# A change to a kernel

A Trainium2 kernel in raw Bass. Each change is traced through the code before it is run; then its result is given, and at the end why.

## The inputs

From the reference program:

~~~python
kernel_name = 'mk_conv_preact_d4_conv_nchw64_r2_539ff7'
~~~

The reference program's inputs, by name, type and shape:

~~~text
x: float32 [8, 32, 128, 128]
L0_conv_sigma: float32 []
L1_conv_proj_weight: float32 [32, 288]
L1_conv_proj_bias: float32 [32]
L1_conv_bn_gamma: float32 [32]
L1_conv_bn_beta: float32 [32]
L1_conv_scale_w: float32 [32, 32]
L1_conv_scale_b: float32 [32]
L2_conv_w_off: float32 [18, 32, 3, 3]
L2_conv_b_off: float32 [18]
L2_conv_gn_off_g: float32 [18]
L2_conv_gn_off_b: float32 [18]
L2_conv_w_dsc: float32 [32, 32, 9, 1]
L2_conv_b_dsc: float32 [32]
L2_conv_gn_g: float32 [32]
L2_conv_gn_b: float32 [32]
L3_conv_weight: float32 [32, 32, 3, 3]
L3_conv_bias: float32 [32]
L3_conv_offset_w: float32 [18, 32, 3, 3]
L3_conv_offset_b: float32 [18]
L3_conv_mod_w: float32 [9, 32, 3, 3]
L3_conv_mod_b: float32 [9]
~~~

## The kernel

This version passes the check below. Parts that the changes do not touch are left out, as marked.

~~~python
from contextlib import ExitStack
import concourse.bass as bass
from concourse import mybir
F32 = mybir.dt.float32
I32 = mybir.dt.int32
U32 = mybir.dt.uint32
ALU = mybir.AluOpType
ACT = mybir.ActivationFunctionType
AX = mybir.AxisListType
B, C, H, W = 8, 32, 128, 128
P = 128
GI = P // C
NG = B // GI
PX = H * W
BANK = 512
GN_EPS = 1e-5
class Space:
# ... lines 18 to 21 left out
    def sb(self, name, shape, dt=F32):
        return self.ctx.enter_context(self.nc.sbuf_tensor(f"{self.tag}_{name}", shape, dt))
    def ps(self, name, shape=(P, BANK), dt=F32):
        return self.ctx.enter_context(self.nc.psum_tensor(f"{self.tag}_{name}", list(shape), dt))
    def sem(self, name):
        self.sems.append(self.nc.alloc_semaphore(f"{self.tag}_{name}"))
        return self.sems[-1]
# ... lines 29 to 41 left out
SNAKE_TAPS = (0, 8, 1, 7, 2, 6, 3, 5)
# ... lines 43 to 50 left out
OFFS = GI * 18 + GI
def blur(nc, x, sigma, x1):
    NB = 16
    CH = B * C // NB
    COLS = NB * W
    Q = COLS // BANK
# ... lines 57 to 60 left out
    with ExitStack() as ctx:
# ... lines 62 to 69 left out
        half = s.sb("half", [P, Q, BANK])
# ... lines 71 to 73 left out
        term = s.sb("term", [P, P])
        sg = s.sb("sigma", [P, 1])
# ... lines 76 to 107 left out
        def _(sp):
            sp.dma_start(sg[:, :], bass.AP(tensor=sigma.tensor, offset=0, ap=[[0, P], [1, 1]])).then_inc(sigma_in, 16)
# ... lines 110 to 118 left out
        def _(pool):
# ... lines 120 to 123 left out
            def norm(t, slot, first):
                pool.wait_ge(rstd_ready, t + 1)
                pool.tensor_tensor(cen[slot][:, :, :], cen[slot][:, :, :], rstd[:, :].unsqueeze(2).to_broadcast((P, NB, W)),
                                   ALU.mult).then_inc(normed, 1)
            in_pairs(pool, CH, norm)
        @block.scalar
        def _(act):
            act.wait_ge(exp_in, 1)
            act.activation(g[:, :], ax2[:, :], ACT.Exp, scale=-0.5).then_inc(exp_done, 1)
            def store(t, slot):
                act.wait_ge(x1_ready, t + 1)
                act.dma_start(x1_v[:, bass.ds(t * NB, NB), :], xs[slot][:, :, :]).then_inc(stored[slot], 16)
            def chunk(t, slot, first):
# ... lines 137 to 143 left out
                act.activation(std[:, :], p_stat[:, 1, 0:NB], ACT.Sqrt, bias=eps[:, :]).then_inc(std_ready, 1)
                for q in range(Q):
# ... lines 146 to 148 left out
                    act.activation(half[:, q, :], p_half[q % 2][:, :], ACT.Copy).then_inc(half_copied, 1)
# ... lines 150 to 152 left out
        def _(dve):
# ... lines 154 to 167 left out
            dve.tensor_tensor(ax2[:, :], ax[:, :], ax[:, :], ALU.mult).then_inc(exp_in, 1)
# ... lines 169 to 186 left out
            def chunk(t, slot, first):
# ... lines 188 to 190 left out
                dve.tensor_reduce(rowsum[:, :], xs[slot][:, :, :], AX.X, ALU.add).then_inc(rowsum_ready, 1)
# ... lines 192 to 194 left out
                dve.tensor_tensor(cen[slot][:, :, :], xs[slot][:, :, :],
                                  p_stat[:, 0, 0:NB].unsqueeze(2).to_broadcast((P, NB, W)), ALU.subtract).then_inc(centred, 1)
                dve.wait_ge(squared, t + 1)
                dve.tensor_reduce(sqsum[:, :], squares[:, :, :], AX.X, ALU.add).then_inc(sqsum_ready, 1)
# ... lines 199 to 236 left out
class Kept:
    VECTORS = ['L1_conv_proj_bias', 'L1_conv_bn_gamma', 'L1_conv_bn_beta', 'L1_conv_scale_b', 'L2_conv_b_off',
               'L2_conv_gn_off_g', 'L2_conv_gn_off_b', 'L2_conv_b_dsc', 'L2_conv_gn_g', 'L2_conv_gn_b', 'L3_conv_bias']
    N_PAR = len(VECTORS) + 1
# ... lines 241 to 252 left out
        self.w_dsc = s.sb("w_dsc", [P, 9, P])
# ... lines 254 to 267 left out
def make_weights(nc, a, k):
# ... lines 269 to 271 left out
    with ExitStack() as ctx:
# ... lines 273 to 275 left out
        rows = s.sb("rows", [k.N_PAR, GI, 32])
# ... lines 277 to 287 left out
        def _(pool):
            pool.memset(rows[:, :, :], 0.0).then_inc(cleared, 1)
# ... lines 290 to 292 left out
        def _(sp):
            sp.dma_start(k.const[:, :], a["const"]).then_inc(const_in, 16)
            sp.wait_ge(cleared, 1)
            for i, name in enumerate(k.VECTORS + ['L3_conv_offset_b']):
                n = a[name].shape[0]
                sp.dma_start(rows[i:i + 1, :, 0:n], bass.AP(tensor=a[name].tensor, offset=0, ap=[[0, 1], [0, GI], [1, n]])).then_inc(rows_in, 16)
            sp.dma_start(rows[k.N_PAR - 1:k.N_PAR, :, 18:27],
                         bass.AP(tensor=a['L3_conv_mod_b'].tensor, offset=0, ap=[[0, 1], [0, GI], [1, 9]])).then_inc(rows_in, 16)
# ... lines 301 to 307 left out
        def _(dve):
# ... lines 309 to 313 left out
            dve.wait_ge(nat_in, 16 * GI * sum(len(j[1]) for j in jobs))
# ... lines 315 to 320 left out
        def _(pe):
            pe.wait_ge(const_in, 16)
            pe.wait_ge(rows_in, 16 * (k.N_PAR + 1))
            pe.transpose(tr[0][:, 0:k.N_PAR], rows[:, :, :].rearrange("v b o -> v (b o)"), k.ident[0:k.N_PAR, 0:k.N_PAR]).then_inc(turned, 1)
            pe.wait_ge(blocks, 2)
            for i, (n, t0, nt) in enumerate(turns, 1):
# ... lines 327 to 332 left out
        def _(act):
            act.wait_ge(turned, 1)
            act.activation(k.par[:, :], tr[0][:, 0:k.N_PAR], ACT.Copy).then_inc(copied, 1)
            for i, (n, t0, nt) in enumerate(turns, 1):
                act.wait_ge(turned, i + 1)
                act.activation(jobs[n][0][:, t0:t0 + nt, :].rearrange("p t o -> p (t o)"), tr[i % 4][:, 0:nt * P],
                               ACT.Copy).then_inc(copied, 1)
PAD = 4
HP = H + 2 * PAD
def gate_conv(nc, k, x1, g):
# ... lines 343 to 345 left out
    UR = BANK // W
    NU = H // UR
    with ExitStack() as ctx:
        s = Space(nc, ctx, f"gateconv{g}")
        xg = s.sb("x", [P, H, W])
        xn = s.sb("xn", [P, H + 2, W + 2])
# ... lines 352 to 354 left out
        hid = [s.sb(f"hid{i}", [P, BANK]) for i in range(2)]
# ... lines 356 to 373 left out
        def _(dve):
# ... lines 375 to 387 left out
            dve.scalar_tensor_tensor(k.norm1[:, g, 1:2], mv[:, 0:1], -1.0, k.norm1[:, g, 0:1], ALU.mult, ALU.mult).then_inc(coef_ready, 1)
            dve.wait_ge(normed, 1)
            dve.tensor_copy(xn[:, 1:H + 1, 0:1], xn[:, 1:H + 1, W:W + 1])
            link(dve.tensor_copy(xn[:, 1:H + 1, W + 1:W + 2], xn[:, 1:H + 1, 1:2]))
            dve.tensor_copy(xn[:, 0, :], xn[:, H, :])
            dve.tensor_copy(xn[:, H + 1, :], xn[:, 1, :]).then_inc(padded, 1)
            def stats(u, slot, first):
                dve.wait_ge(hid_ready, u + 1)
                dve.bn_stats(hst[:, bass.ds(u, 1), :].rearrange("p u s -> p (u s)"), hid[slot][:, :]).then_inc(hid_used, 1)
# ... lines 397 to 400 left out
        def _(act):
            act.wait_ge(var_ready, 1)
            act.activation(std[:, :], mv[:, 1:2], ACT.Sqrt, bias=k.eps[:, :]).then_inc(std_ready, 1)
            act.wait_ge(coef_ready, 1)
            act.activation(xn[:, 1:H + 1, 1:W + 1], xg[:, :, :], ACT.Identity, bias=k.norm1[:, g, 1:2],
                           scale=k.norm1[:, g, 0:1]).then_inc(normed, 1)
            def silu(u, slot, first):
# ... lines 408 to 410 left out
                act.activation(hid[slot][:, :], acc[slot][:, :], ACT.Silu, bias=k.vec('L1_conv_proj_bias')).then_inc(hid_ready, 1)
            in_pairs(act, NU, silu)
        @block.tensor
        def _(pe):
            pe.wait_ge(padded, 1)
            def conv(u, slot, first):
                if not first:
                    pe.wait_ge(hid_ready, u - 1)
                for t in range(9):
                    dy, dx = divmod(t, 3)
                    ins = pe.matmul(acc[slot][:, :], k.w_gate[:, t, :], xn[:, bass.ds(u * UR + dy, UR), dx:dx + W],
# ... lines 422 to 424 left out
def gate_scale(nc, k):
    with ExitStack() as ctx:
# ... lines 427 to 454 left out
        def _(act):
            act.wait_ge(var_in, 1)
            act.activation(std[:, :], mu[:, :], ACT.Sqrt, bias=k.eps[:, :], scale=1.0 / NG).then_inc(std_ready, 1)
            act.wait_ge(logits_ready, 1)
            act.activation(sig[:, :], p_log[:, 0:NG], ACT.Sigmoid, bias=k.vec('L1_conv_scale_b')).then_inc(sig_ready, 1)
        @block.vector
        def _(dve):
# ... lines 462 to 467 left out
            link(dve.tensor_reduce(mu[:, :], p_mean[:, 0:NG], AX.X, ALU.add))
            link(dve.tensor_scalar(mu[:, :], mu[:, :], 1.0 / NG, None, ALU.mult))
            link(dve.tensor_scalar(d[:, :], k.hidden[:, :, 0], mu[:, :], None, ALU.subtract))
            link(dve.tensor_tensor(e[:, :], d[:, :], d[:, :], ALU.mult))
            dve.tensor_tensor(e[:, :], e[:, :], k.hidden[:, :, 1], ALU.add).then_inc(spread_in, 1)
            dve.wait_ge(spread_ready, 1)
            dve.tensor_reduce(mu[:, :], p_var[:, 0:NG], AX.X, ALU.add).then_inc(var_in, 1)
            dve.wait_ge(std_ready, 1)
            link(dve.reciprocal(std[:, :], std[:, :]))
            link(dve.tensor_tensor(std[:, :], std[:, :], k.vec('L1_conv_bn_gamma'), ALU.mult))
            dve.tensor_scalar(pooled[:, :], d[:, :], std[:, :], k.vec('L1_conv_bn_beta'), ALU.mult, ALU.add).then_inc(pooled_ready, 1)
            dve.wait_ge(sig_ready, 1)
            link(dve.tensor_scalar(sig[:, :], sig[:, :], 0.1, None, ALU.add))
            dve.tensor_tensor(k.gate[:, :, :], k.norm1[:, :, :], sig[:, :].unsqueeze(2).to_broadcast((P, NG, 2)), ALU.mult)
def residual(nc, k, base, inner, func, scale, bias, result, xn, g):
    base_v, result_v = (t.rearrange("(g b) c h w -> g (b c) h w", g=NG)[g] for t in (base, result))
    UR = 8
    NU = H // UR
    HALF = UR // 2
    with ExitStack() as ctx:
# ... lines 488 to 505 left out
        def _(sp):
            for u in range(NU):
                if inner is not None:
# ... lines 509 to 513 left out
        def _(pool):
            for r in (PAD - 1, PAD + H):
                pool.memset(xn[:, r, PAD - 1:PAD + W + 1], 0.0)
            for c in (PAD - 1, PAD + W):
                pool.memset(xn[:, PAD:PAD + H, c:c + 1], 0.0)
# ... lines 519 to 523 left out
        def _(act):
            for u in range(NU):
                if inner is not None:
# ... lines 527 to 533 left out
                act.activation(act_out[u % 2][:, :, :], src, func, bias=bias, scale=scale).then_inc(act_ready, 1)
            act.wait_ge(var_ready, 1)
            act.activation(std[:, :], mv[:, 1:2], ACT.Sqrt, bias=k.eps[:, :]).then_inc(std_ready, 1)
            act.wait_ge(coef_ready, 1)
            act.activation(xn[:, PAD:PAD + H, PAD:PAD + W], xg[:, :, :], ACT.Identity, bias=coef[:, 1:2], scale=coef[:, 0:1])
        @block.vector
        def _(dve):
# ... lines 541 to 544 left out
                dve.wait_ge(chain, n[0])
            for u in range(NU):
                dve.wait_ge(loaded[u], 16)
                dve.wait_ge(act_ready, u + 1)
                v = xg[:, u * UR:(u + 1) * UR, :]
                dve.tensor_tensor(v, v, act_out[u % 2][:, :, :], ALU.add).then_inc(sum_ready, 1)
                dve.wait_ge(sum_ready, u + 1)
                for i in range(2):
                    ins = dve.bn_stats(st[:, 2 * u + i, :], xg[:, u * UR + i * HALF:u * UR + (i + 1) * HALF, :].rearrange("p h w -> p (h w)"))
            link(ins)
            dve.bn_aggr(mv[:, :], st[:, :, :].rearrange("p u s -> p (u s)")).then_inc(var_ready, 1)
# ... lines 556 to 561 stand in the diff
    TR = 8
    NT = H // TR
    with ExitStack() as ctx:
        s = Space(nc, ctx, f"snakeoff{g}")
        raw = s.sb("raw", [P, H, W])
        tanh = [s.sb(f"tanh{i}", [P, TR, W]) for i in range(2)]
        st = s.sb("stats", [P, NU, 6])
        mv = s.sb("mean_var", [P, 2])
        gm = s.sb("group_mean", [P, 1])
        d = s.sb("d", [P, 1])
        e = s.sb("e", [P, 1])
# ... lines 573 to 577 left out
        p_off = [s.ps(f"off{i}", [P, TR, 32]) for i in range(2)]
# ... lines 579 to 593 left out
        def _(pe):
            def conv(u, slot, first):
                if not first:
                    pe.wait_ge(raw_ready, u - 1)
                for t in range(9):
                    dy, dx = divmod(t, 3)
                    ins = pe.matmul(acc[slot][:, :], k.w_off2[:, t, :],
                                    xn[:, bass.ds(u * UR + (PAD - 1 + dy), UR), PAD - 1 + dx:PAD - 1 + dx + W],
# ... lines 602 to 617 left out
        def _(act):
            def evacuate(u, slot, first):
                act.wait_ge(conv_done, u + 1)
                act.activation(raw[:, bass.ds(u * UR, UR), :].rearrange("p h w -> p (h w)"), acc[slot][:, :], ACT.Identity,
                               bias=k.vec('L2_conv_b_off')).then_inc(raw_ready, 1)
            in_pairs(act, NU, evacuate)
            act.wait_ge(var_ready, 1)
            act.activation(std[:, :], p_var[:, 0:1], ACT.Sqrt, bias=k.eps[:, :]).then_inc(std_ready, 1)
            act.wait_ge(coef_ready, 1)
            def squash(t, slot, first):
                if not first:
                    act.wait_ge(sums_ready, t - 1)
                act.activation(tanh[slot][:, :, :], raw[:, bass.ds(t * TR, TR), :], ACT.Tanh, bias=coef[:, 1:2],
                               scale=coef[:, 0:1]).then_inc(tanh_ready, 1)
            in_pairs(act, NT, squash)
        @block.vector
        def _(dve):
# ... lines 635 to 639 left out
            def stats(u, slot, first):
                dve.wait_ge(raw_ready, u + 1)
                dve.bn_stats(st[:, bass.ds(u, 1), :].rearrange("p u s -> p (u s)"),
                             raw[:, bass.ds(u * UR, UR), :].rearrange("p h w -> p (h w)")).then_inc(stats_done, 1)
# ... lines 644 to 650 left out
            link(dve.tensor_tensor(d[:, :], d[:, :], d[:, :], ALU.mult))
            dve.tensor_tensor(e[:, :], d[:, :], mv[:, 1:2], ALU.add).then_inc(var_in, 1)
            dve.wait_ge(std_ready, 1)
            link(dve.reciprocal(std[:, :], std[:, :]))
            link(dve.tensor_tensor(coef[:, 0:1], std[:, :], k.vec('L2_conv_gn_off_g'), ALU.mult))
            link(dve.tensor_tensor(d[:, :], gm[:, :], coef[:, 0:1], ALU.mult))
            dve.tensor_tensor(coef[:, 1:2], k.vec('L2_conv_gn_off_b'), d[:, :], ALU.subtract).then_inc(coef_ready, 1)
            def keep(t, slot, first):
                dve.wait_ge(sums_ready, t + 1)
                dve.tensor_copy(off[:, bass.ds(t * TR, TR), :], p_off[slot][:, :, :]).then_inc(off_ready, 1)
            in_pairs(dve, NT, keep)
def snake(nc, k, xn, off, pre, g):
    UR = 8
    NU = H // UR
    COLS = UR * W
    REACH = [abs(t - 4) for t in SNAKE_TAPS]
# ... lines 667 to 684 stand in the diff
        diff = s.sb("diff", [P, DR, HP])
        dk = [s.sb(f"dk{i}", [P, DR, P]) for i in range(2)]
# ... lines 687 to 692 stand in the diff
        mv = s.sb("mean_var", [P, 2])
        gm = s.sb("group_mean", [P, 1])
        d = s.sb("d", [P, 1])
        e = s.sb("e", [P, 1])
        std = s.sb("std", [P, 1])
        p_d = [s.ps(f"d{i}") for i in range(2)]
        p_t = [s.ps(f"t{i}", [P, COLS]) for i in range(2)]
        p_o = s.ps("o", [P, COLS])
# ... lines 701 to 707 stand in the diff
        v_used = s.sem("v_used")
        p_ready = s.sem("p_ready")
        p_used = s.sem("p_used")
        t_ready = s.sem("t_ready")
        t_copied = s.sem("t_copied")
        w_done = s.sem("w_done")
        out_ready = s.sem("out_ready")
        out_copied = s.sem("out_copied")
        ob_stats = s.sem("ob_stats")
        stored = s.sem("stored")
        mean_in = s.sem("mean_in")
# ... lines 719 to 723 left out
        def units(eng, body):
            body(0, True, False)
            with eng.Fori(1, NU - 1) as u:
# ... lines 727 to 729 left out
        def _(sp):
            def store(u, first, last):
                sp.wait_ge(out_copied, u + 1)
                sp.dma_start(pre[:, bass.ds(u * UR, UR), :].rearrange("p h w -> p (h w)"), ob[:, :]).then_inc(stored, 16)
# ... lines 734 to 736 left out
        def _(pe):
            def turn_d(u, q, first):
                tap, n = SNAKE_TAPS[q], REACH[q]
                if q == 0:
                    pe.wait_ge(diff_ready, u + 1)
                for i, (r0, nr) in enumerate(GROUPS[q]):
                    G = first_g[q] + i
                    if not (first and G < 2):
                        pe.wait_ge(dk_copied, u * NG_ + (G - 1))
                    for r in range(nr):
                        ins = pe.transpose(p_d[G % 2][:, r * P:(r + 1) * P], diff[:, 4 - n + r0 + r, tap:tap + W], k.ident)
                    ins.then_inc(turned, 1)
# ... lines 749 to 776 stand in the diff
                    ins = pe.matmul(p_o[:, half * BANK:(half + 1) * BANK], k.w_dsc[:, SNAKE_TAPS[q], :],
                                    tk[q % 2][:, half * BANK:(half + 1) * BANK], start=False, stop=(q == NS - 1))
                ins.then_inc(w_done, 1)
            pe.wait_ge(padded, 1)
            turn_d(0, 0, True)
            def unit(u, first, last):
                for q in range(NS):
                    if q < NS - 1:
                        turn_d(u, q + 1, first)
                    elif not last:
                        turn_d(u + 1, 0, False)
                    add_products(u, q, first)
# ... lines 789 to 795 stand in the diff
            weigh(NU - 1, NS - 1)
            pe.wait_ge(mean_in, 1)
            pe.matmul(p_d[0][:, 0:1], k.quad_mean, mv[:, 0:1], start=True, stop=True).then_inc(mean_ready, 1)
            pe.wait_ge(var_in, 1)
            pe.matmul(p_d[1][:, 0:1], k.quad_mean, e[:, :], start=True, stop=True).then_inc(var_ready, 1)
        @block.scalar
        def _(act):
            def copy_d(u, q, first):
                if not (first and q < 2):
                    if q >= 2:
                        v, p = u * NV + first_v[q - 1], u * NP_ + first_p[q - 1]
                    else:
                        v, p = (u - 1) * NV + (first_v + [NV])[q + NS - 1], (u - 1) * NP_ + (first_p + [NP_])[q + NS - 1]
                    act.wait_ge(v_ready, v)
                    act.wait_ge(p_ready, p)
                for i, (r0, nr) in enumerate(GROUPS[q]):
                    G = first_g[q] + i
# ... lines 813 to 831 stand in the diff
                    if q < NS - 1:
# ... lines 833 to 839 stand in the diff
                        else:
                            copy_out_loop(u)
            def copy_out_loop(u):
                act.wait_ge(w_done, u * NS)
                act.wait_ge(stored, (u - 1) * 16)
                act.wait_ge(ob_stats, u - 1)
                act.activation(ob[:, :], p_o[:, :], ACT.Identity, bias=k.vec('L2_conv_b_dsc')).then_inc(out_copied, 1)
            units(act, unit)
# ... lines 848 to 875 stand in the diff
            n = [0]
            def link(ins):
                n[0] += 1
                ins.then_inc(chain, 1)
                dve.wait_ge(chain, n[0])
            dve.tensor_copy(xn[:, 0:PAD, PAD:PAD + W], xn[:, PAD:PAD + 1, PAD:PAD + W].to_broadcast((P, PAD, W)))
            link(dve.tensor_copy(xn[:, PAD + H:HP, PAD:PAD + W], xn[:, PAD + H - 1:PAD + H, PAD:PAD + W].to_broadcast((P, PAD, W))))
            dve.tensor_copy(xn[:, :, 0:PAD], xn[:, :, PAD:PAD + 1].to_broadcast((P, HP, PAD)))
            dve.tensor_copy(xn[:, :, PAD + W:HP], xn[:, :, PAD + W - 1:PAD + W].to_broadcast((P, HP, PAD))).then_inc(padded, 1)
            dve.wait_ge(padded, 1)
            def differences(u):
# ... lines 887 to 906 stand in the diff
                clips(u, slot)
                dve.wait_ge(clip_ready, u + 1)
                for q in range(NS):
                    if q == NS - 1 and not last:
                        dve.wait_ge(turned, u * NG_ + NG_)
# ... lines 912 to 924 stand in the diff
                unit(i * 2, 0, False)
# ... lines 926 to 931 stand in the diff
            dve.wait_ge(mean_in, 1)
            dve.wait_ge(mean_ready, 1)
            link(dve.tensor_copy(gm[:, :], p_d[0][:, 0:1]))
            link(dve.tensor_tensor(d[:, :], mv[:, 0:1], gm[:, :], ALU.subtract))
            link(dve.tensor_tensor(d[:, :], d[:, :], d[:, :], ALU.mult))
            dve.tensor_tensor(e[:, :], d[:, :], mv[:, 1:2], ALU.add).then_inc(var_in, 1)
            dve.wait_ge(std_ready, 1)
            link(dve.reciprocal(std[:, :], std[:, :]))
            link(dve.tensor_tensor(k.snake_gn[:, 0:1], std[:, :], k.vec('L2_conv_gn_g'), ALU.mult))
            link(dve.tensor_tensor(d[:, :], gm[:, :], k.snake_gn[:, 0:1], ALU.mult))
            dve.tensor_tensor(k.snake_gn[:, 1:2], k.vec('L2_conv_gn_b'), d[:, :], ALU.subtract)
def dcn_offsets(nc, k, xn, offs, g):
    UR = 8
    NU = H // UR
    K2 = 9
    with ExitStack() as ctx:
# ... lines 948 to 956 left out
        p_t = [s.ps(f"t{i}", [P, UR, GI, 32]) for i in range(2)]
# ... lines 958 to 969 left out
        def _(pe):
            def turn_back(u, slot, first):
# ... lines 972 to 974 left out
                for r in range(UR):
                    ins = pe.transpose(p_t[slot][:, r, :, :].rearrange("p b o -> p (b o)"), cm[slot][:, r, :], k.ident)
                ins.then_inc(turned, 1)
            def conv(u, slot, first):
                if not first:
                    pe.wait_ge(cm_ready, u - 1)
                for half in range(2):
                    for t in range(9):
                        dy, dx = divmod(t, 3)
                        ins = pe.matmul(acc[slot][:, half * BANK:(half + 1) * BANK], k.w_off3[:, t, :],
                                        xn[:, bass.ds(u * UR + (4 * half + PAD - 1 + dy), 4), PAD - 1 + dx:PAD - 1 + dx + W],
# ... lines 986 to 1003 left out
        def _(act):
            def bias(u, slot, first):
# ... lines 1006 to 1008 left out
                act.activation(cm[slot][:, :, :].rearrange("p h w -> p (h w)"), acc[slot][:, :], ACT.Identity, bias=k.bias3).then_inc(cm_ready, 1)
            def sigmoid(u, slot, first):
# ... lines 1011 to 1013 left out
                act.activation(sig[slot][:, :, :, :], p_t[slot][:, :, :, 18:27], ACT.Sigmoid).then_inc(sig_ready, 1)
            bias(0, 0, True)
            bias(1, 1, True)
            sigmoid(0, 0, True)
            bias(2, 0, False)
            sigmoid(1, 1, True)
            bias(3, 1, False)
            with act.Fori(2, NU // 2) as i:
                sigmoid(i * 2 - 2, 0, False)
                bias(i * 2, 0, False)
                sigmoid(i * 2 - 1, 1, False)
                bias(i * 2 + 1, 1, False)
# ... lines 1026 to 1028 left out
        def _(dve):
            def unit(u, slot, first):
                dve.wait_ge(sig_ready, u + 1)
                o = p_t[slot][:, :, :, 0:18]
                dve.tensor_reduce(msum[slot][:, :, :], sig[slot][:, :, :, :], AX.X, ALU.add).then_inc(msum_ready, 1)
                dve.tensor_reduce(far[:, bass.ds(u, 1)], o, AX.XYZ, ALU.max, apply_absolute_value=True)
# ... lines 1035 to 1038 left out
                dve.tensor_scalar(keep[slot][:, :, GI * 18:OFFS], msum[slot][:, :, :], 1.0 / K2, None, ALU.mult).then_inc(keep_ready, 1)
# ... lines 1040 to 1047 left out
        def _(sp):
            def store(u, slot, first):
                sp.wait_ge(keep_ready, u + 1)
                sp.dma_start(offs[bass.ds(u * UR, UR), :, :].rearrange("h w f -> w h f"), keep[slot][:, :, :]).then_inc(stored[slot], 16)
# ... lines 1052 to 1054 left out
def dcn_gather(nc, k, xn, offs, table, x3, out, g):
    x3_v, out_v = (t.rearrange("(g b) c h w -> g (b c) h w", g=NG)[g] for t in (x3, out))
    table_v = table.rearrange("(b h w) c -> b w h c", b=GI, h=H)
    UR = 4
    NU = H // UR
    with ExitStack() as ctx:
# ... lines 1061 to 1069 left out
        def rows(eng, n, body):
            body(0, True)
            with eng.Fori(1, n) as u:
                body(u, False)
        @block.scalar
        def _(act):
            def stage(u, first):
                if not first:
                    act.wait_ge(turned, u)
                act.activation(win[:, :, :], xn[:, bass.ds(u * UR + PAD, UR), PAD:PAD + W], ACT.Copy).then_inc(win_ready, 1)
            rows(act, NU, stage)
        @block.tensor
        def _(pe):
# ... lines 1083 to 1089 left out
            rows(pe, NU, turn_rows)
        @block.vector
        def _(dve):
# ... lines 1093 to 1097 left out
            rows(dve, NU, copy)
        @block.sync
        def _(sp):
            def store(u, first):
                sp.wait_ge(tb_ready, u + 1)
                for b in range(GI):
                    sp.dma_start(table_v[b, :, bass.ds(u * UR, UR), :], tb[:, :, b * C:(b + 1) * C]).then_inc(stored, 16)
            rows(sp, NU, store)
# ... lines 1106 to 1108 left out
def gather_rows(nc, k, offs, table, x3_v, out_v, tag, h0, n_rows):
    K2 = 9
    with ExitStack() as ctx:
        s = Space(nc, ctx, f"gather{tag}")
        off = s.sb("off", [P, OFFS])
# ... lines 1114 to 1129 left out
        near = [s.sb(f"near{i}", [P, 4, GI, C]) for i in range(3)]
        prod = s.sb("prod", [P, 4, GI, C])
        half = s.sb("half", [P, 2, P])
        samp = [s.sb(f"samp{i}", [P, P]) for i in range(2)]
        tk = [s.sb(f"tk{i}", [P, P]) for i in range(2)]
        p_t = [s.ps(f"t{i}") for i in range(2)]
        p_o = s.ps("o")
# ... lines 1137 to 1146 left out
        w_done = s.sem("w_done")
# ... lines 1148 to 1153 left out
        def rows(eng, body):
            body(0, True)
            with eng.Fori(1, n_rows) as h:
                body(h, False)
        @block.sync
        def _(sp):
            def load(h, first):
                if not first:
                    sp.wait_ge(index_ready, h)
                sp.dma_start(off[:, :], offs[bass.ds(h + h0, 1), :, :].rearrange("h w f -> (h w) f")).then_inc(loaded, 16)
                if not first:
                    sp.wait_ge(ob_ready, h)
                sp.dma_start(xr[:, :], x3_v[:, bass.ds(h + h0, 1), :].rearrange("p h w -> p (h w)")).then_inc(x3_loaded, 16)
                sp.wait_ge(ob_ready, h + 1)
                sp.dma_start(out_v[:, bass.ds(h + h0, 1), :].rearrange("p h w -> p (h w)"), ob[:, :]).then_inc(stored, 16)
# ... lines 1169 to 1188 left out
        def _(dve):
            dve.wait_ge(iota_done, 2)
            dve.memset(row[:, :], float(h0)).then_inc(chain, 1)
# ... lines 1192 to 1235 left out
            def row_of(h, first):
# ... lines 1237 to 1240 left out
                for t in range(K2):
# ... lines 1242 to 1247 left out
                    dve.tensor_tensor(half[:, :, :].rearrange("p s (b c) -> p s b c", b=GI), prod[:, 0:2, :, :], prod[:, 2:4, :, :],
                                      ALU.add).then_inc(half_ready, 1)
# ... lines 1250 to 1254 left out
                    dve.tensor_tensor(samp[t % 2][:, :], half[:, 0, :], half[:, 1, :], ALU.add).then_inc(samp_ready, 1)
                dve.wait_ge(w_done, h * K2 + K2)
# ... lines 1257 to 1259 left out
                dve.scalar_tensor_tensor(ob[:, :], p_o[:, 0:W], k.vec('L3_conv_bias'), xr[:, :], ALU.add, ALU.add).then_inc(ob_ready, 1)
            rows(dve, row_of)
        @block.tensor
        def _(pe):
            def row_of(h, first):
                for t in range(K2):
# ... lines 1266 to 1270 left out
                    pe.transpose(p_t[t % 2][:, 0:P], samp[t % 2][:, :], k.ident).then_inc(turned, 1)
# ... lines 1272 to 1274 left out
                    pe.matmul(p_o[:, 0:W], k.w_dcn[:, t, :], tk[t % 2][:, :], start=(t == 0), stop=(t == K2 - 1)).then_inc(w_done, 1)
            rows(pe, row_of)
        @block.scalar
        def _(act):
            def row_of(h, first):
                for t in range(K2):
                    act.wait_ge(turned, h * K2 + (t + 1))
                    if t == 0 and not first:
                        act.wait_ge(w_done, h * K2)
                    elif t >= 2 or not first:
                        act.wait_ge(w_done, h * K2 + (t - 1))
                    act.activation(tk[t % 2][:, :], p_t[t % 2][:, 0:P], ACT.Copy).then_inc(tk_ready, 1)
            rows(act, row_of)
def dcn_dense(nc, k, xn, offs, x3, out, g):
    x3_v, out_v = (t.rearrange("(g b) c h w -> g (b c) h w", g=NG)[g] for t in (x3, out))
    UR = 8
    NU = H // UR
    COLS = UR * W
    K2 = 9
    HB = UR * GI
    WR = UR + 2
    GROUPS = [(i, min(4, 3 * WR - i)) for i in range(0, 3 * WR, 4)]
    NG_ = len(GROUPS)
    ON_POOL = [(0, 1), (2,)]
    ON_DVE = [(3, 4), (5,), (6,), (7,), (8,)]
    MV, MP = len(ON_DVE), len(ON_POOL)
    NV, NP_ = MV * K2, MP * K2
    RV, RP = 3, 2
    PAIRS_V, PAIRS_P = sum(len(x) == 2 for x in ON_DVE), sum(len(x) == 2 for x in ON_POOL)
    assert NG_ % 2 == 0 and NV % RV == 0 and NP_ % RP == 0
    with ExitStack() as ctx:
# ... lines 1306 to 1308 left out
        off = [s.sb(f"off{i}", [P, UR, OFFS]) for i in range(2)]
# ... lines 1310 to 1312 left out
        prod_v = [s.sb(f"prod_v{i}", [P, UR, P]) for i in range(RV)]
        prod_p = [s.sb(f"prod_p{i}", [P, UR, P]) for i in range(RP)]
        more_v = s.sb("more_v", [P, UR, P])
        more_p = s.sb("more_p", [P, UR, P])
        tk = [s.sb(f"tk{i}", [P, COLS]) for i in range(2)]
        xr = s.sb("x3", [P, COLS])
        p_w = [s.ps(f"w{i}") for i in range(2)]
        p_t = [s.ps(f"t{i}", [P, COLS]) for i in range(2)]
        p_o = s.ps("o", [P, COLS])
# ... lines 1322 to 1328 left out
        v_pair = s.sem("v_pair")
        p_pair = s.sem("p_pair")
        v_ready = s.sem("v_ready")
        v_used = s.sem("v_used")
        p_ready = s.sem("p_ready")
        p_used = s.sem("p_used")
        t_copied = s.sem("t_copied")
        w_done = s.sem("w_done")
# ... lines 1337 to 1341 left out
        def _(sp):
            def unit(u, slot, first, last):
                if not first:
                    sp.wait_ge(weights_ready, u - 1)
                sp.dma_start(off[slot][:, :, :], offs[bass.ds(u * UR, UR), :, :].rearrange("h w f -> w h f")).then_inc(off_in[slot], 16)
                if not (first and slot == 0):
                    finish(u - 1)
                sp.dma_start(xr[:, :], x3_v[:, bass.ds(u * UR, UR), :].rearrange("p h w -> p (h w)")).then_inc(x3_in, 16)
            def finish(u):
                sp.wait_ge(out_done, u + 1)
                sp.dma_start(out_v[:, bass.ds(u * UR, UR), :].rearrange("p h w -> p (h w)"), xr[:, :]).then_inc(stored, 16)
# ... lines 1353 to 1356 left out
        def _(act):
            def stage(u):
                act.activation(win[:, :, :], xn[:, bass.ds(u * UR + (PAD - 1), WR), PAD - 1:PAD + W + 1], ACT.Copy).then_inc(win_ready, 1)
            def copy_rows(u, slot, i):
                act.wait_ge(turned, u * NG_ + (i + 1))
                r0, nr = GROUPS[i]
                act.activation(xw[slot][:, r0:r0 + nr, :].rearrange("p r c -> p (r c)"), p_w[i % 2][:, 0:nr * P], ACT.Copy).then_inc(xw_copied, 1)
# ... lines 1364 to 1366 left out
            def unit(u, slot, first, last):
                if not last:
                    act.wait_ge(turned, u * NG_ + NG_)
                    stage(u + 1)
                    if not (first and slot == 0):
                        act.wait_ge(v_ready, u * NV)
                        act.wait_ge(p_ready, u * NP_)
                for t in range(K2):
                    if t < NG_ and not last:
                        copy_rows(u + 1, 1 - slot, t)
                    act.wait_ge(v_used, u * NV + (t + 1) * MV)
                    act.wait_ge(p_used, u * NP_ + (t + 1) * MP)
                    if not (first and slot == 0 and t < 2):
                        act.wait_ge(w_done, u * K2 + (t - 1))
                    ts = (slot + t) % 2
                    act.activation(tk[ts][:, :], p_t[ts][:, :], ACT.Copy).then_inc(t_copied, 1)
            in_pairs_last(act, NU, unit)
        @block.tensor
        def _(pe):
            def turn_rows(u, i, first):
# ... lines 1387 to 1389 left out
                if not (first and i < 2):
                    pe.wait_ge(xw_copied, u * NG_ + (i - 1))
# ... lines 1392 to 1395 left out
            def weigh(u, t, ts, first):
                pe.wait_ge(t_copied, u * K2 + (t + 1))
# ... lines 1398 to 1402 left out
                ins.then_inc(w_done, 1)
            for i in range(NG_):
                turn_rows(0, i, True)
            def unit(u, slot, first, last):
                for t in range(K2):
# ... lines 1408 to 1410 left out
                    if not (first and slot == 0 and t < 2):
                        pe.wait_ge(t_copied, u * K2 + (t - 1))
                    at, total = 0, MV + MP
                    for m_all, n0, ring, ready, used in ((MV, t * MV, prod_v, v_ready, v_used), (MP, t * MP, prod_p, p_ready, p_used)):
                        for m in range(m_all):
                            pe.wait_ge(ready, u * (m_all * K2) + (n0 + m + 1))
# ... lines 1417 to 1419 left out
                            ins.then_inc(used, 1)
# ... lines 1421 to 1428 left out
        def multiply(eng, u, slot, t, groups, n0, per, ring, more, ready, pair, pairs, used, fresh):
            p0 = 0
            for m, terms in enumerate(groups):
                N = n0 + m
                if not (fresh and N < len(ring)):
                    eng.wait_ge(used, u * per + (N - len(ring) + 1))
                for i, d in enumerate(terms):
                    dy, dx = divmod(d, 3)
                    rows = xw[slot][:, dx * WR + dy:dx * WR + dy + UR, :].rearrange("p r (b c) -> p (r b) c", b=GI)
                    f = weight[:, t, d, :].unsqueeze(2).to_broadcast((P, HB, C))
                    o = (ring[N % len(ring)] if i == 0 else more)[:, :, :]
                    ins = eng.tensor_tensor(o.rearrange("p r (b c) -> p (r b) c", b=GI), rows, f, ALU.mult)
                if len(terms) == 2:
                    p0 += 1
                    ins.then_inc(pair, 1)
                    eng.wait_ge(pair, u * (pairs * K2) + (t * pairs + p0))
                    o = ring[N % len(ring)][:, :, :]
                    ins = eng.tensor_tensor(o, o, more[:, :, :], ALU.add)
                ins.then_inc(ready, 1)
        @block.gpsimd
        def _(pool):
            def unit(u, slot, first, last):
                pool.wait_ge(weights_ready, u + 1)
                pool.wait_ge(xw_copied, u * NG_ + NG_)
# ... lines 1453 to 1456 left out
        def _(dve):
# ... lines 1458 to 1477 left out
            def make_weights_(u, slot, fresh):
                if not fresh:
                    dve.wait_ge(p_ready, u * NP_)
                    dve.wait_ge(v_ready, u * NV)
# ... lines 1482 to 1485 left out
            def finish(u):
                dve.wait_ge(w_done, u * K2 + K2)
                dve.wait_ge(x3_in, u * 16 + 16)
                dve.scalar_tensor_tensor(xr[:, :], p_o[:, :], k.vec('L3_conv_bias'), xr[:, :], ALU.add, ALU.add).then_inc(out_done, 1)
            make_hats(0, 0)
            def unit(u, slot, first, last):
                fresh = first and slot == 0
                make_weights_(u, slot, fresh)
                dve.wait_ge(weights_ready, u + 1)
                dve.wait_ge(xw_copied, u * NG_ + NG_)
# ... lines 1496 to 1503 left out
def build(nc, a, out):
# ... lines 1505 to 1510 left out
    with ExitStack() as ctx:
# ... lines 1512 to 1517 left out
        xn = ctx.enter_context(nc.sbuf_tensor("xn", [P, HP, HP], F32))
        for g in range(NG):
            residual(nc, k, x1, None, ACT.Silu, k.gate[:, g, 0:1], k.gate[:, g, 1:2], x2, xn, g)
            with nc.sbuf_tensor(f"snake_off{g}", [P, H, 32], F32) as off:
# ... lines 1522 to 1539 left out
        for slot, tap in enumerate(SNAKE_TAPS):
# ... lines 1541 to 1560 left out
~~~

## The check

Each version is built for the chip and then run in the instruction-level simulator with its race detector on. The run must end, and the outputs must be finite and agree with the reference within bounds. A version can fail by a data race, a semaphore race, a deadlock, NaN or inf, wrong values, a read of memory that it has not written, or a refusal by the build. The simulator fills memory that was never written with NaN and refuses most reads of bytes that still belong to an earlier tile. The race detector takes semaphore waits and drains, with what follows from them, as order. Queue order serves between TensorE's matmuls and transposes, except in the row-tile case below; on another engine it does not order a compute instruction's write after an earlier compute instruction's read, whatever the distance. It also counts as data races, when nothing orders them, two engines on one PSUM bank and 32-partition quadrant, reads included; two matmuls from different row tiles of one tiling mode into one bank and quadrant; and two Pool instructions in which different Q7 cores both read or both write the same 16 partitions, the cores being counted from each operand's start partition. A wait on an engine's compute instruction covers its earlier compute instructions. Most reads of SBUF or PSUM bytes last written under another tensor's name are refused, padding included.

## Change 1, to the kernel above

~~~diff
--- before.py
+++ after.py
@@ -556,6 +556,23 @@
             dve.wait_ge(std_ready, 1)
             link(dve.reciprocal(coef[:, 0:1], std[:, :]))
             dve.scalar_tensor_tensor(coef[:, 1:2], mv[:, 0:1], -1.0, coef[:, 0:1], ALU.mult, ALU.mult).then_inc(coef_ready, 1)
+def schedule(groups):
+    steps, ready, late = [], {}, None
+    for m, terms in enumerate(groups):
+        for i, term in enumerate(terms):
+            steps.append((True, m, i, term))
+            if len(terms) == 1:
+                ready[m] = len(ready)
+            if late is not None:
+                steps.append((False, late, 0, None))
+                ready[late] = len(ready)
+                late = None
+        if len(terms) == 2:
+            late = m
+    if late is not None:
+        steps.append((False, late, 0, None))
+        ready[late] = len(ready)
+    return steps, ready
 def snake_offsets(nc, k, xn, off, g):
     UR = BANK // W
     NU = H // UR
@@ -667,18 +684,20 @@
     NS = len(SNAKE_TAPS)
     DR = UR + 7
     GROUPS = [[(r, min(4, UR - 1 + 2 * n - r)) for r in range(0, UR - 1 + 2 * n, 4)] for n in REACH]
-    ON_POOL = [2, 2, 2, 2, 2, 1, 1, 0]
-    ON_DVE = [2 * n - m for n, m in zip(REACH, ON_POOL)]
-    NV, NP_, NG_ = sum(ON_DVE), sum(ON_POOL), sum(len(x) for x in GROUPS)
+    POOL_TERMS = {4: [((0, 0), (1, 0)), ((0, 1),)], 3: [((0, 0), (1, 0)), ((0, 1),)], 2: [((0, 0),)], 1: [((0, 0),)]}
+    DVE_TERMS = {4: [((1, 1), (0, 2)), ((1, 2), (0, 3)), ((1, 3),)], 3: [((1, 1), (0, 2)), ((1, 2),)],
+                 2: [((1, 0), (0, 1)), ((1, 1),)], 1: [((1, 0),)]}
+    ON_POOL = [POOL_TERMS[n] for n in REACH]
+    ON_DVE = [DVE_TERMS[n] for n in REACH]
+    for n in REACH:
+        assert sorted(sum(POOL_TERMS[n] + DVE_TERMS[n], ())) == [(sg, j) for sg in (0, 1) for j in range(n)]
+    NV, NP_, NG_ = (sum(len(x) for x in y) for y in (ON_DVE, ON_POOL, GROUPS))
+    PAIRS_V, PAIRS_P = (sum(len(m) == 2 for x in y for m in x) for y in (ON_DVE, ON_POOL))
     RV, RP = 4, 2
     assert NV % RV == 0 and NP_ % RP == 0 and NG_ % 2 == 0
-    first_v = [sum(ON_DVE[:q]) for q in range(NS)]
-    first_p = [sum(ON_POOL[:q]) for q in range(NS)]
+    first_v = [sum(len(x) for x in ON_DVE[:q]) for q in range(NS)]
+    first_p = [sum(len(x) for x in ON_POOL[:q]) for q in range(NS)]
     first_g = [sum(len(x) for x in GROUPS[:q]) for q in range(NS)]
-    def terms(q):
-        n = REACH[q]
-        order = [(sg, j) for j in range(n) for sg in (0, 1)]
-        return order[:ON_POOL[q]], order[ON_POOL[q]:]
     BASE_J = [0, 8, 14, 18]
     with ExitStack() as ctx:
         s = Space(nc, ctx, f"snake{g}")
@@ -687,6 +706,10 @@
         clip = [s.sb(f"clip{i}", [P, 2, 20, UR, GI]) for i in range(2)]
         prod_v = [s.sb(f"prod_v{i}", [P, UR, P]) for i in range(RV)]
         prod_p = [s.sb(f"prod_p{i}", [P, UR, P]) for i in range(RP)]
+        more_v = [s.sb(f"more_v{i}", [P, UR, P]) for i in range(2)]
+        more_p = [s.sb(f"more_p{i}", [P, UR, P]) for i in range(2)]
+        relu = s.sb("relu", [P, 2, 20, UR, GI])
+        minus = s.sb("minus", [P, 4])
         tk = [s.sb(f"tk{i}", [P, COLS]) for i in range(2)]
         ob = s.sb("ob", [P, COLS])
         st = s.sb("stats", [P, 2 * NU, 6])
@@ -701,7 +724,11 @@
         chain = s.sem("vector_chain")
         padded = s.sem("padded")
         diff_ready = s.sem("diff_ready")
+        minus_ready = s.sem("minus_ready")
+        relu_ready = s.sem("relu_ready")
         clip_ready = s.sem("clip_ready")
+        v_pair = s.sem("v_pair")
+        p_pair = s.sem("p_pair")
         turned = s.sem("turned")
         dk_copied = s.sem("dk_copied")
         v_ready = s.sem("v_ready")
@@ -749,28 +776,22 @@
             def add_products(u, q, first):
                 if not (first and q < 2):
                     pe.wait_ge(t_copied, u * NS + (q - 1))
-                pool_terms, dve_terms = terms(q)
-                total = 2 * REACH[q]
-                at = 0
-                for engine, n_terms, n0, ring, ready, used in (("v", len(dve_terms), first_v[q], prod_v, v_ready, v_used),
-                                                               ("p", len(pool_terms), first_p[q], prod_p, p_ready, p_used)):
-                    per = NV if engine == "v" else NP_
-                    for m in range(n_terms):
+                at, total = 0, len(ON_DVE[q]) + len(ON_POOL[q])
+                for groups, n0, per, ring, ready, used in ((ON_DVE[q], first_v[q], NV, prod_v, v_ready, v_used),
+                                                           (ON_POOL[q], first_p[q], NP_, prod_p, p_ready, p_used)):
+                    for m in range(len(groups)):
                         pe.wait_ge(ready, u * per + (n0 + m + 1))
                         for r in range(UR):
                             ins = pe.matmul(p_t[q % 2][:, r * W:(r + 1) * W], ring[(n0 + m) % len(ring)][:, r, :], k.ident,
-                                            start=(at == 0 and r % 4 == 0), stop=(at == total - 1 and r % 4 == 3), is_transpose=True,
-                                            skip_group_check=False)
+                                            start=(at == 0 and r % 4 == 0), stop=(at == total - 1 and r % 4 == 3), is_transpose=True)
                         ins.then_inc(used, 1)
                         at += 1
-                return ins
-            def middle_taps(u, first):
+            def middle_tap(u, first):
                 if not first:
                     pe.wait_ge(out_copied, u)
                 for half in range(2):
-                    for t in range(9):
-                        pe.matmul(p_o[:, half * BANK:(half + 1) * BANK], k.w_dsc[:, t, :],
-                                  xn[:, bass.ds(u * UR + (PAD + 4 * half), 4), t:t + W], start=(t == 0), stop=False)
+                    pe.matmul(p_o[:, half * BANK:(half + 1) * BANK], k.w_dsc[:, 4, :],
+                              xn[:, bass.ds(u * UR + (PAD + 4 * half), 4), 4:4 + W], start=True, stop=False)
             def weigh(u, q):
                 pe.wait_ge(t_copied, u * NS + (q + 1))
                 for half in range(2):
@@ -789,7 +810,7 @@
                     if q == 0 and not first:
                         weigh(u - 1, NS - 1)
                     if q == 1:
-                        middle_taps(u, first)
+                        middle_tap(u, first)
                     if q > 0:
                         weigh(u, q - 1)
             units(pe, unit)
@@ -813,19 +834,24 @@
                     act.wait_ge(turned, u * NG_ + (G + 1))
                     act.activation(dk[q % 2][:, r0:r0 + nr, :].rearrange("p r c -> p (r c)"), p_d[G % 2][:, 0:nr * P],
                                    ACT.Copy).then_inc(dk_copied, 1)
-            def copy_t(u, q, first):
-                m = q + 1
-                act.wait_ge(v_used, u * NV + (first_v + [NV])[q + 1])
-                act.wait_ge(p_used, u * NP_ + (first_p + [NP_])[q + 1])
-                if not (first and q < 2):
-                    act.wait_ge(w_done, u * NS + (q - 1))
-                act.activation(tk[q % 2][:, :], p_t[q % 2][:, :], ACT.Copy).then_inc(t_copied, 1)
+            def relus(u, first):
+                if not first:
+                    act.wait_ge(clip_ready, u)
+                for sg in range(2):
+                    for j in range(4):
+                        w = 2 * (4 - j)
+                        ins = act.activation(relu[:, sg, BASE_J[j]:BASE_J[j] + w, :, :],
+                                             off[:, bass.ds(u * UR, UR), 0:w * GI].rearrange("p r (s b) -> p s r b", b=GI),
+                                             ACT.Relu, bias=minus[:, j:j + 1], scale=1.0 if sg == 0 else -1.0)
+                ins.then_inc(relu_ready, 1)
             def copy_out(u, first):
                 act.wait_ge(w_done, u * NS + NS)
                 if not first:
                     act.wait_ge(stored, u * 16)
                     act.wait_ge(ob_stats, u)
                 act.activation(ob[:, :], p_o[:, :], ACT.Identity, bias=k.vec('L2_conv_b_dsc')).then_inc(out_copied, 1)
+            act.wait_ge(minus_ready, 4)
+            relus(0, True)
             copy_d(0, 0, True)
             def unit(u, first, last):
                 for q in range(NS):
@@ -833,7 +859,8 @@
                         copy_d(u, q + 1, first)
                     elif not last:
                         copy_d(u + 1, 0, False)
-                    copy_t(u, q, first)
+                    if q == 1 and not last:
+                        relus(u + 1, False)
                     if q == 0 and not first:
                         if last:
                             copy_out(u - 1, False)
@@ -848,28 +875,45 @@
             copy_out(NU - 1, False)
             act.wait_ge(var_ready, 1)
             act.activation(std[:, :], p_d[1][:, 0:1], ACT.Sqrt, bias=k.eps[:, :]).then_inc(std_ready, 1)
-        def product(eng, out_ap, slot, q, sg, j, on_vector):
+        def multiply(eng, u, slot, q, groups, n0, per, ring, more, ready, pair, pairs, pairs0, used, fresh, between):
             n = REACH[q]
-            r = n + j if sg == 0 else n - 1 - j
-            rows = dk[q % 2][:, r:r + UR, :].rearrange("p r (b c) -> p (r b) c", b=GI)
-            f = clip[slot][:, sg, BASE_J[j] + q, :, :].rearrange("p r b -> p (r b)").unsqueeze(2).to_broadcast((P, UR * GI, C))
-            o = out_ap[:, :, :].rearrange("p r (b c) -> p (r b) c", b=GI)
-            if on_vector and j:
-                return eng.scalar_tensor_tensor(o, f, float(-j if sg == 0 else j), rows, ALU.add, ALU.mult)
-            return eng.tensor_tensor(o, f, rows, ALU.mult)
+            steps, number = schedule(groups)
+            p0 = 0
+            for at, (is_product, m, i, term) in enumerate(steps):
+                if at == (len(steps) + 1) // 2:
+                    between()
+                N = n0 + number[m]
+                place = ring[N % len(ring)]
+                if not is_product:
+                    eng.wait_ge(pair, u * pairs + (pairs0 + p0))
+                    eng.tensor_tensor(place[:, :, :], place[:, :, :], more[(pairs0 + p0) % 2][:, :, :], ALU.add).then_inc(ready, 1)
+                    continue
+                if i == 0 and not (fresh and N < len(ring)):
+                    eng.wait_ge(used, u * per + (N - len(ring) + 1))
+                if i == 1:
+                    p0 += 1
+                sg, j = term
+                r = n + j if sg == 0 else n - 1 - j
+                rows = dk[q % 2][:, r:r + UR, :].rearrange("p r (b c) -> p (r b) c", b=GI)
+                f = clip[slot][:, sg, BASE_J[j] + q, :, :].rearrange("p r b -> p (r b)").unsqueeze(2).to_broadcast((P, UR * GI, C))
+                o = (place if i == 0 else more[(pairs0 + p0) % 2])[:, :, :].rearrange("p r (b c) -> p (r b) c", b=GI)
+                ins = eng.tensor_tensor(o, f, rows, ALU.mult)
+                if i == 1:
+                    ins.then_inc(pair, 1)
+                elif len(groups[m]) == 1:
+                    ins.then_inc(ready, 1)
+            if len(steps) == 1:
+                between()
+        def pairs_before(groups, q):
+            return sum(len(m) == 2 for x in groups[:q] for m in x)
         @block.gpsimd
         def _(pool):
             def unit(u, slot, first):
                 pool.wait_ge(clip_ready, u + 1)
                 for q in range(NS):
-                    for m, (sg, j) in enumerate(terms(q)[0]):
-                        assert j == 0
-                        N = first_p[q] + m
-                        if m == 0:
-                            pool.wait_ge(dk_copied, u * NG_ + first_g[q] + len(GROUPS[q]))
-                        if not (first and slot == 0 and N < RP):
-                            pool.wait_ge(p_used, u * NP_ + (N - RP + 1))
-                        product(pool, prod_p[N % RP], slot, q, sg, j, False).then_inc(p_ready, 1)
+                    pool.wait_ge(dk_copied, u * NG_ + (first_g[q] + len(GROUPS[q])))
+                    multiply(pool, u, slot, q, ON_POOL[q], first_p[q], NP_, prod_p, more_p, p_ready, p_pair, PAIRS_P,
+                             pairs_before(ON_POOL, q), p_used, first and slot == 0, lambda: None)
             in_pairs(pool, NU, unit)
         @block.vector
         def _(dve):
@@ -887,20 +931,29 @@
                 dve.tensor_tensor(diff[:, :, :], xn[:, bass.ds(u * UR + 1, DR), :], xn[:, bass.ds(u * UR, DR), :],
                                   ALU.subtract).then_inc(diff_ready, 1)
             def clips(u, slot):
+                dve.wait_ge(relu_ready, u + 1)
                 for sg in range(2):
-                    for j in range(4):
-                        w = 2 * (4 - j)
-                        lo, hi = (float(j), float(j + 1)) if sg == 0 else (float(-j - 1), float(-j))
-                        ins = dve.tensor_scalar(clip[slot][:, sg, BASE_J[j]:BASE_J[j] + w, :, :],
-                                                off[:, bass.ds(u * UR, UR), 0:w * GI].rearrange("p r (s b) -> p s r b", b=GI), lo, hi, ALU.max, ALU.min)
+                    ins = dve.tensor_scalar(clip[slot][:, sg, :, :, :], relu[:, sg, :, :, :], 1.0, 1.0 if sg == 0 else -1.0,
+                                            ALU.min, ALU.mult)
                 ins.then_inc(clip_ready, 1)
+            def add_x(u, q, first):
+                dve.wait_ge(v_used, u * NV + (first_v + [NV])[q + 1])
+                dve.wait_ge(p_used, u * NP_ + (first_p + [NP_])[q + 1])
+                if not (first and q < 2):
+                    dve.wait_ge(w_done, u * NS + (q - 1))
+                tap = SNAKE_TAPS[q]
+                dve.tensor_tensor(tk[q % 2][:, :].rearrange("p (r w) -> p r w", w=W), p_t[q % 2][:, :].rearrange("p (r w) -> p r w", w=W),
+                                  xn[:, bass.ds(u * UR + PAD, UR), tap:tap + W], ALU.add).then_inc(t_copied, 1)
             def stats(u):
                 dve.wait_ge(out_copied, u + 1)
                 for i in range(2):
                     ins = dve.bn_stats(st[:, bass.ds(2 * u + i, 1), :].rearrange("p u s -> p (u s)"), ob[:, i * BANK:(i + 1) * BANK])
                 ins.then_inc(ob_stats, 1)
+            for j in range(4):
+                dve.memset(minus[:, j:j + 1], float(-j)).then_inc(minus_ready, 1)
             differences(0)
             def unit(u, slot, first, last=False):
+                fresh = first and slot == 0
                 if not (first and slot == 0):
                     if not first:
                         dve.wait_ge(p_ready, (u - 1) * NP_)
@@ -912,13 +965,14 @@
                         differences(u + 1)
                     if q == 3 and not (first and slot == 0):
                         stats(u - 1)
-                    for m, (sg, j) in enumerate(terms(q)[1]):
-                        N = first_v[q] + m
-                        if m == 0:
-                            dve.wait_ge(dk_copied, u * NG_ + first_g[q] + len(GROUPS[q]))
-                        if not (first and slot == 0 and N < RV):
-                            dve.wait_ge(v_used, u * NV + (N - RV + 1))
-                        product(dve, prod_v[N % RV], slot, q, sg, j, True).then_inc(v_ready, 1)
+                    dve.wait_ge(dk_copied, u * NG_ + (first_g[q] + len(GROUPS[q])))
+                    def between():
+                        if q > 0:
+                            add_x(u, q - 1, fresh)
+                        elif not fresh:
+                            add_x(u - 1, NS - 1, False)
+                    multiply(dve, u, slot, q, ON_DVE[q], first_v[q], NV, prod_v, more_v, v_ready, v_pair, PAIRS_V,
+                             pairs_before(ON_DVE, q), v_used, fresh, between)
             unit(0, 0, True)
             unit(1, 1, True)
             with dve.Fori(1, NU // 2 - 1) as i:
@@ -926,6 +980,7 @@
                 unit(i * 2 + 1, 1, False)
             unit(NU - 2, 0, False)
             unit(NU - 1, 1, False, True)
+            add_x(NU - 1, NS - 1, False)
             stats(NU - 1)
             dve.wait_ge(ob_stats, NU)
             dve.bn_aggr(mv[:, :], st[:, :, :].rearrange("p u s -> p (u s)")).then_inc(mean_in, 1)
~~~

### Trace

1. Hunks in order.
   - New `schedule(groups)` returns an ordered step list and a completion number per group.
   - Term tables `POOL_TERMS` and `DVE_TERMS` replace the counts. `NV`, `NP_`, `first_v`, `first_p` are now counted in groups, and `PAIRS_V/P` are new.
   - New buffers: `more_v`, `more_p` (two 4 KiB tiles each), `relu` (5120 B) and `minus` (16 B).
   - New semaphores: `minus_ready`, `relu_ready`, `v_pair`, `p_pair`.
   - PE: `add_products` runs over groups; `middle_taps` becomes `middle_tap` (tap 4 only).
   - ACT: `copy_t` goes and `relus` comes.
   - `product` becomes `multiply`, used by Pool and DVE.
   - DVE: `clips` reads `relu`; `add_x` writes `tk` from `p_t` plus `xn`; four memsets; a final `add_x(NU - 1, NS - 1, False)`.

2. Counts. `REACH` is 4,4,3,3,2,2,1,1. DVE groups are 3,3,2,2,2,2,1,1, so `NV`=16. Pool groups are 2,2,2,2,1,1,1,1, so `NP_`=12. `NG_`=4·4+3·4=28. The three parity asserts hold. `PAIRS_V`=2+2+1+1+1+1=8 and `PAIRS_P`=4. The term assert for n=4: Pool (0,0),(1,0),(0,1), DVE (1,1),(0,2),(1,2),(0,3),(1,3), which is all eight. n=3 has six, n=2 four, n=1 two. All match.

3. `schedule` for DVE n=4. The steps are T00, T01, T10, F0, T11, T20, F1, with `ready`={0:0, 2:1, 1:2}. Increments of `v_ready` come from F0, T20, F1, which are numbers 0, 1, 2. PE reads `ring[(n0 + m) % len(ring)]` after `ready >= n0+m+1`, so it takes sum 0, single group 2, sum 1. The slots written are `N = n0 + number[m]`, the same order. Pool n=4 or 3: T00 (N=n0+1), T01, T10 (N=n0), F0. The increments are T10 then F0, again in number order.

4. Can a ring wait look ahead of what PE can finish? DVE's largest N is n0+2, waiting for `v_used` n0-1. Pool's T00 waits for `p_used` n0. Both concern earlier taps only, whose products are all issued. In unit 0, tap 1 on DVE has N=3 (fresh, no wait), N=5 (waits 2) and N=4 (waits 1). In unit 1, N=0 waits 16-3=13, so product 12, the last user of slot 0, is consumed. No slot is overwritten early.

5. Pair waits. T01 raises p0 to 1, writes `more[(pairs0+1)%2]` and increments `pair` to u·pairs+pairs0+1. F0 waits for that number and reads the same tile. T11 uses p0=2 and F1 waits for 2. The wait on T01 also covers T00, so `place` is complete.
   Is `more` overwritten while an older F still reads it? Queue order does not order a write after a read here. Pair k+2 writes the tile read by F of pair k. Between them F of pair k+1 waited on that pair's T, which was issued after F of pair k in every listed schedule (T11 follows F0; in a one-pair tap T01 follows the earlier tap's F). With 8 and 4 pairs per unit the parity carries over, so this closes on DVE and Pool.

6. `dk` reuse. `copy_d(u,q)` waits `v_ready` at `first_v[q-1]` and `p_ready` likewise. The increment reaching that number is the last step of tap q-2 (F, or the lone T), so all its reads of `dk[q%2]` are covered. For q=0 the index is 7, taps 0..6; for q=1 it is `NV`, the whole unit.

7. `between()` placement. Seven steps fire at index 4, four at index 2; one step gives index 1, never reached, and `if len(steps) == 1` calls it. It runs exactly once per tap. `add_x` therefore covers taps 0..6 in the unit, tap 7 in the next unit's tap 0, and the last by the added call. `t_copied` reaches 8·NU, as `weigh(NU - 1, NS - 1)` needs.

8. `add_x` ordering. It waits for all `v_used` and `p_used` of the tap, so `p_t[q%2]` is complete. PE writes that pair of banks again at tap q+2, after `t_copied >= u*8+(q+1)`. Meanwhile PE works on the other p_t, in different banks. `tk[q%2]` was last read by `weigh` of tap q-2, whose count is u·8+q-1, exactly the wait. In unit 1, tap 0 waits 7, meaning `weigh(0,6)`. One PSUM and one SBUF input are legal for VectorE by the Trainium skill's PSUM page, which bars only a second PSUM tensor input. `xn` padding is covered by `dve.wait_ge(padded, 1)`.

9. Deadlock through the new DVE role? At tap q DVE waits in `add_x(q-1)` for PE's `add_products(q-1)`. Before that PE needs `turn_d(q)`, `add_x(q-3)` and `weigh(q-2)`, which waits for `add_x(q-2)`, done at DVE tap q-1. `turn_d(q)` needs ACT's `copy_d(q)`, which of the products needs only those through tap q-2. At tap 7 DVE waits `turned` 28; PE turns tap 7 in its iteration 6, after `weigh(u,4)`, already supplied. At a unit's start, `add_x(u-1,7)` needs `add_products(u-1,7)`, which follows `turn_d(u,0)`, for which `differences(u)` ran at the preceding DVE tap 7. No cycle.

10. `relus`. Widths 8,6,4,2 at bases 0,8,14,18 fill all 20 entries for both signs. `relus(u+1)` waits `clip_ready >= u+1`, so `clips(u)` has read the tile; `clips(u)` waits `relu_ready` u+1. ACT reaches it after `copy_d(u,2)`, which needed unit u products, so clips(u) is past. `relus(0)` waits for four memsets, issued by DVE ahead of any wait on ACT. Unit NU-1 skips the next one by `not last`. `off` now has an ACT reader; it was filled in the earlier function, whose PE likewise reads `xn` from `residual` with no wait shown. The boundary's barrier lines are left out, though the cross-engine handoff already exists.

11. Values. Sign 0: min(relu(off-j),1) equals clip(off,j,j+1)-j. Sign 1: -min(relu(-off-j),1) equals clip(off,-j-1,-j)+j. The dropped eight middle taps return as `xn[..., tap:tap + W]` inside `tk`, weighted by the same `SNAKE_TAPS[q]`. Tap 4 starts both `p_o` halves before `weigh(u,0)`, after `weigh(u-1,7)`. The sum is unchanged.

12. `clip[slot]` reuse at u: Pool's reads are covered by `p_ready` (u-1)·12, DVE's own by the `v_used` waits in unit u-1. With `copy_t` gone from ACT, the final `p_d` matmuls are still ordered, since `mean_in` comes from DVE, which waited on `dk_copied` for all groups.

13. Space. xn 73984, off 16384, diff 8160, dk 15360, clip 10240, prod_v 16384, prod_p 8192, more 16384, relu 5120, tk 8192, ob 4096, st 768 sum to 183264 B. Five kept weights, if all are [P,9,P] like `w_dsc`, add 23040, giving 206304. The Trainium skill's SBUF page gives about 208 KiB usable. That leaves about 6,500 B for identity, means and small vectors; `k.const`'s width is left out, so a small risk remains.

14. Weighing. No fault is found. The riskiest new access is `add_x` writing `tk` from `p_t` on the same queue as the products; it closes by `dve.wait_ge(w_done, u * NS + (q - 1))` and PE's wait on `t_copied`. The `more` tiles close by the `pair` wait. The residual doubt is the SBUF total. The forecast is a pass.

Verdict before the run: it passes the check (chance of passing: 83 in 100).

### Result

The version passed the check.

## Why change 1 passed

A near version failed with a data race:

~~~text
RaceCondition: Single-core race (core 0)
READ(snake0_prod_v1) without proper synchronization with prior op WRITE(snake0_prod_v1) which is DVE instruction #475, but this READ is only synchronized with DVE instructions through #474.
Prior Instruction I-4468 : DVE TensorTensor wait:S[snake0_v_pair]>=2 out=[dt.float32@snake0_prod_v1_set:[[1024, 128], [1, 1024]]] in=[dt.float32@snake0_prod_v1_set:[[1024, 128], [1, 1024]], dt.float32@snake0_more_v0_set:[[1024, 128], [1, 1024]]] op=AluOpType.add  update:S[snake0_v_ready]++1
[cut]
~~~

From that version to this one:

~~~diff
--- before.py
+++ after.py
@@ -562,4 +562,6 @@
         for i, term in enumerate(terms):
             steps.append((True, m, i, term))
+            if len(terms) == 1:
+                ready[m] = len(ready)
             if late is not None:
                 steps.append((False, late, 0, None))
@@ -568,6 +570,4 @@
         if len(terms) == 2:
             late = m
-        else:
-            ready[m] = len(ready)
     if late is not None:
         steps.append((False, late, 0, None))
~~~

The weakest place is the match between completion order and slot number. PE waits `ready` at `n0 + m + 1`, then reads `ring[(n0 + m) % len(ring)]`. The k-th increment must therefore come from the write to the k-th slot.

For a four-reach DVE tap the steps are T00, T01, T10, F0, T11, T20, F1. `if len(terms) == 1: ready[m] = len(ready)` now stands ahead of the late add, giving {0:0, 2:1, 1:2}. That is the order in which F0, T20 and F1 increment `v_ready`.

The near version numbered the single group in the `else` branch, after the late add, giving {0:0, 1:1, 2:2}. T20 still incremented second, so `v_ready` 2 released PE to read slot 1 while F1 was yet to finish it. The message matches: the prior write is the add that waits `snake0_v_pair` >= 2, writes `snake0_prod_v1` and reads `snake0_more_v0`. It is DVE #475, and the read is ordered only through #474, which is likely T20.

The deciding rule comes from the code and the message: a counting wait covers only instructions up to the one whose increment meets it. The simulator pass settles nothing about the chip.

The trace in hindsight. The forecast was right. Step 3 decided it by setting {0:0, 2:1, 1:2} beside the increment order; step 4 then cleared the ring waits. Step 14 named the `tk` write as riskiest, though the near failure lay in the numbering.

Step 9 is false where it says that before `add_products(q-1)` PE needs "weigh(q-2)". That call follows `add_products(q-1)` in the same iteration; the one before it is `weigh(q-3)`, which needs `add_x(q-3)`. The conclusion of no cycle stands.

Step 10 rested on a left-out boundary for `off`, and step 13 on unseen kept tensors. The result settles both for the simulator and the build.

To carry over. When a change defers some completions on a shared counting semaphore, list the increments in issue order and check that each one's number is the ring slot that the consumer reads after that count.
